# A change to a kernel

A Trainium2 kernel in raw Bass. Each change is traced through the code before it is run; then its result is given, and at the end why.

## The kernel

This version passes the check below. Parts that the changes do not touch are left out, as marked.

~~~python
import itertools
from contextlib import ExitStack
import concourse.bass as bass
from concourse import mybir
F32 = mybir.dt.float32
BF16 = mybir.dt.bfloat16
I16 = mybir.dt.int16
I32 = mybir.dt.int32
ALU = mybir.AluOpType
ACT = mybir.ActivationFunctionType
P = 128
F = 39
D = 32
Q = 4
HID = 64
HALF_HID = HID // 2
FIN1 = 64
CONV2 = 128
B = 2048
TILES = B // P
CHUNKS = 2 * TILES
PAIRS = TILES // 2
PLACES = 32
# ... lines 24 to 26 left out
COLS = Q * SLICE
# ... lines 28 to 30 left out
STEPS = len(PRODUCTS)
LAST = STEPS - 1
FH = -(-F // 2)
SLOT = 32
TOP = F - SLOT
F1A = -(-F // 4)
F1B = -(-TOP // 4)
F1 = F1A + F1B
GS = HID + F
GM = 2 * F
# ... lines 41 to 59 stand in the diff
LEFT, = set(range(1, F // 2 + 1)) - {min((ROTATION[v][g] - ROTATION[u][g]) % F, (ROTATION[u][g] - ROTATION[v][g]) % F)
                                     for u, v in PRODUCTS if v < 4 for g in range(THIRDS)}
ROTATION.append((0, LEFT))
COPIES = len(ROTATION)
AGAIN = max(r for rs in ROTATION for r in rs)
XROWS = F + AGAIN
BANKS = 2
PAIR = [(0, 2), (1, 3)]
RING = 4
AHEAD = 3
NEMB = 2
# ... lines 71 to 83 stand in the diff
        def sem(name):
            return ctx.enter_context(nc.semaphore(name))
        ids_tile = [sb(f"ids_tile{u}", [P, F], I32) for u in range(2)]
        emb = [sb(f"emb{u}", [P, F * D], F32) for u in range(NEMB)]
        turned = sb("turned", [P, 2, PLACES, GS], F32)
        gst = [turned[:, u] for u in range(2)]
        copies = sb("copies", [P, 2 * COPIES - 1, COLS], F32)
        x_copy = [[copies[0:ROWS, 4 * s + u if u < 4 else 8, :] for s in range(2 if u < 4 else 1)] for u in range(COPIES)]
        blocks = sb("blocks", [P, 2 * RING, SLICE], F32)
        xdiag = sb("xdiag", [P, HALF, GM], F32)
        arena = sb("arena", [P, (FH + F1) * 2 * P], F32)
        gram2 = arena[:, 0:FH * 2 * P].rearrange("p (h b) -> p h b", h=FH)
        gram1 = arena[:, FH * 2 * P:].rearrange("p (h b) -> p h b", h=F1)
        weights = sb("weights", [P, N_FIN + N_MLP], F32)
        ends = list(itertools.accumulate([0, FH * CONV2, F1 * FIN1, F1B * FIN1, T1, T1, T1 // P * T2, T1 // P, T2 // P, T2 // P]))
        w_fin2, w_fin1, w_swapped, wt1a, wt1b, wt2, bias1, bias2, wt3 = [weights[:, a:b] for a, b in zip(ends, ends[1:])]
# ... lines 100 to 103 left out
        w_pairs = sb("w_pairs", [P, STEPS, HID + HALF_HID], F32)
        hid_high = sb("hid_high", [P, 512], F32)
        fin_half = sb("fin_half", [FIN1, P], F32)
        z_conv2 = sb("z_conv2", [P, P], F32)
        z_rest = sb("z_rest", [FIN1 + DENSE, P], F32)
        dense_rows = sb("dense_rows", [P, TILES // 4, P], F32)
# ... lines 110 to 132 stand in the diff
        fin = sums[:, 2, :]
        misc = sums[:, 3, :]
        fin_conv2 = fin[:, 0:P]
        fin_final1 = fin[:, P:2 * P]
        outs2 = fin[:, 2 * P:4 * P].rearrange("p (m b) -> p m b", m=T2 // P)
        outs1 = misc[:, :].rearrange("p (m b) -> p m b", m=T1 // P)
        ids_loaded = [sem(f"ids_loaded{u}") for u in range(2)]
        gathered = [[sem(f"gathered{u}_{s}") for s in range(len(PARTS))] for u in range(NEMB)]
# ... lines 141 to 156 stand in the diff
        mlp_loaded = sem("mlp_loaded")
        w_ready = sem("w_ready")
        dense_loaded = sem("dense_loaded")
        cleared = sem("cleared")
        xt_ready = sem("xt_ready")
        spilled_first = [sem(f"spilled_first{u}") for u in range(2)]
        spilled = [sem(f"spilled{u}") for u in range(2)]
# ... lines 164 to 176 left out
        l1_act = sem("l1_act")
        l2_done = sem("l2_done")
        l2_act = sem("l2_act")
# ... lines 180 to 191 stand in the diff
        N_GROUPS = len(GROUPS)
# ... lines 193 to 198 stand in the diff
            return PAIRS_A_CHUNK * chunk + BANKS * t + bank + 1
        def gram_places(k, chunk, j):
            n = GROUPS[j] * Q
            col = k % 2 * HALF * Q + 2 * sum(GROUPS[:j]) * Q + k // 2 * P
            group = hidden[:, j] if chunk == CHUNKS - 1 and j < 2 else gram
            return slice(col, col + 2 * n), group[:, :, 0:n * F].rearrange("p u (b i) -> p i u b", i=F)
        def late(chunk, j):
# ... lines 206 to 231 stand in the diff
                             ).then_inc(ids_loaded[u], 16)
            def spill(p, u, some=range(len(PARTS))):
                tile = 2 * p + u
                if since(tile, 2) and 0 in some:
                    for v in range(COPIES):
                        for k in range(2):
                            if k or len(x_copy[v]) == 2:
# ... lines 239 to 250 stand in the diff
                                     xt[u, 0:AGAIN, :, :].rearrange("f h n -> (f h n)").rearrange("(a b) -> a b", a=16)
                                     ).then_inc(spilled[u], 16)
                    for h in range(2):
                        sp.dma_start(
                            xt[u, part, h, :].rearrange("f (s d) -> s f d", d=D),
                            emb[u][h::2, part.start * D:part.stop * D].rearrange("s (f d) -> s f d", d=D),
# ... lines 257 to 262 stand in the diff
                    sp.wait_ge(spilled[u], 16 * SPILLS * (p + 1))
                for v in LOAD_ORDER:
                    if v in SPILL_AT and k == 1 and chunk // 2 + 1 < TILES and (chunk > 1 or v != SPILL_AT[-1]):
                        spill((chunk // 2 + 1) // 2, 1 - u, [SPILL_AT.index(v)])
                    ahead = len(x_copy[v])
                    if since(chunk, ahead):
# ... lines 269 to 276 stand in the diff
                if chunk == 1:
                    spill(0, 1, [len(PARTS) - 1])
# ... lines 279 to 288 stand in the diff
                    sp.dma_start(weights[:, N_FIN:], layers).then_inc(mlp_loaded, 16)
            sp.wait_ge(y_copied, TILES)
            sp.dma_start(y_out, y_col[:, :]).then_inc(stored, 16)
# ... lines 292 to 321 stand in the diff
                if t == 0 and since(chunk, 2):
                    pe.wait_ge(hid_turned, 2 * chunk - 2)
                for bank in range(BANKS):
                    pe.wait_ge(multiplied, pairs_done(chunk, t, bank))
                    for c in range(2):
                        at = 2 * ((PAIRS_A_CHUNK * k + BANKS * t + bank) % RING) + c
                        mm = nc.tensor.matmul(hidden[64 * c:64 * c + 64, k % 2, bank, :],
                                              w_pairs[0:ROWS, t, bank * HALF_HID:bank * HALF_HID + HID],
                                              blocks[0:ROWS, at, :], start=(t == 0), stop=(t == LAST))
                    mm.then_inc(hid_pairs, 1)
            def gram_group(k, chunk, j):
# ... lines 333 to 339 stand in the diff
                into = gram
                if chunk == CHUNKS - 1 and j < 2:
                    into = hidden[:, j]
                elif chunk == CHUNKS - 1:
                    pe.wait_ge(gram_out, N_GROUPS * chunk)
                    pe.wait_ge(gram2_out, 1)
                elif since(group, 1):
                    pe.wait_ge(gram_out, group)
                for r in range(2 * GROUPS[j]):
                    place = 2 * sum(GROUPS[:j]) + r
                    for half in range(2):
                        rows = slice(64 * half, 64 * half + 64)
                        mm = nc.tensor.matmul(into[0:GS, half, r * GM:(r + 1) * GM],
                                              gst[k // 2][rows, 2 * place + k % 2, :],
                                              xdiag[rows, place, :], start=True, stop=True)
                mm.then_inc(gram_filled, 1)
            def final_sums(tile, u, j):
# ... lines 357 to 365 left out
                for n in range(n_all * j // 3, n_all * (j + 1) // 3):
                    if n < FH:
                        mm = nc.tensor.matmul(fin_conv2, w_fin2[:, n, :], gram2[:, n, cols],
                                              start=(n == 0), stop=(n == FH - 1))
                    else:
                        h = n - FH
                        c = h % 2
                        mm = nc.tensor.matmul(fin_final1[64 * c:64 * c + 64, :], w_fin1[:, h, :],
                                              gram1[:, h, cols], start=(h < 2), stop=(h >= F1 - 2))
                if j == 2:
                    mm.then_inc(fin_done, 1)
            def layer1(tile):
# ... lines 378 to 380 left out
                for m in range(T1 // P):
                    nc.tensor.matmul(outs1[:, m, :], wt1a[:, m * P:(m + 1) * P], z_conv2[:, :],
                                     start=True, stop=False)
                    mm = nc.tensor.matmul(outs1[:, m, :], wt1b[0:FIN1 + DENSE, m * P:(m + 1) * P], z_rest[:, :],
                                          start=False, stop=True)
                mm.then_inc(l1_done, 1)
            def layer2(tile):
                pe.wait_ge(l1_act, tile + 1)
                for m in range(T2 // P):
                    for c in range(T1 // P):
                        mm = nc.tensor.matmul(outs2[:, m, :], wt2[:, c, m * P:(m + 1) * P], act1[:, c, :],
                                              start=(c == 0), stop=(c == T1 // P - 1))
                mm.then_inc(l2_done, 1)
            def layer3(tile):
                pe.wait_ge(l2_act, tile + 1)
                for c in range(T2 // P):
# ... lines 397 to 425 stand in the diff
                    chunk = 4 * p + k
                    for t in range(STEPS):
                        hidden_step(k, chunk, t)
                        if t in (2, 4, 6):
                            j = t // 2 - 1
                            if k or not first:
                                gram_group((k - 1) % 4, chunk - 1, j)
                            if k == 1 and not first:
                                final_sums(2 * p - 1, 1, j)
                            if k == 3:
                                if first and j == 0:
# ... lines 437 to 461 left out
        def _(act):
            def sort_hidden(k, chunk):
                if since(chunk, 1):
                    act.wait_ge(hid_turned, 2 * chunk - 1)
                for bank in range(BANKS):
                    act.wait_ge(hid_pairs, pairs_done(chunk, LAST, bank))
                    for c in range(2):
                        q, other = 2 * c + bank, 2 * c + 1 - bank
                        op = nc.scalar.activation(hid_high[32 * q:32 * q + 32, :],
                                                  hidden[32 * other:32 * other + 32, k % 2, bank, :], ACT.Copy)
                op.then_inc(hid_sorted, 1)
                act.wait_ge(hid_sorted, 2 * chunk + 1)
                for q in (1, 3):
# ... lines 475 to 495 stand in the diff
                    rows = slice(32 * q, 32 * q + 32)
                    op = nc.scalar.activation(
                        xdiag[rows, places, q % 2 * F:(q % 2 + 1) * F],
                        gst[k // 2][rows, 2 * places.start + k % 2:2 * places.stop:2, HID:GS], ACT.Copy)
                op.then_inc(xdiag_ready, 1)
            def gram_copy(k, tile, chunk, j):
                act.wait_ge(gram_filled, N_GROUPS * chunk + j + 1)
                if k % 2 == 0 and j == 0 and since(tile, 2):
                    act.wait_ge(fin_done, tile - 1)
                cols, g = gram_places(k, chunk, j)
                def copy(out, i, rows, last_copy=False):
# ... lines 507 to 512 left out
                for c in range(4):
                    rows = slice(c * SLOT, (c + 1) * SLOT)
                    copy(gram1[rows, 0:len(range(c, F, 4))], slice(c, F, 4), slice(HID, HID + SLOT))
                    rows = slice(c * SLOT, c * SLOT + TOP)
                    copy(gram1[rows, F1A:F1A + len(range(c, TOP, 4))], slice(SLOT + c, F, 4),
                         slice(HID + SLOT, GS), last_copy=(c == 3))
            def fin_half_copy(tile):
                act.wait_ge(fin_done, tile + 1)
                nc.scalar.activation(fin_half[:, :], fin_final1[64:128, :], ACT.Copy).then_inc(fin_half_out, 1)
# ... lines 522 to 531 left out
            def pair_body(p, first):
                for k in range(4):
                    chunk, tile, done = 4 * p + k, 2 * p + k // 2, 2 * p - 2 + k // 2
                    for t in range(STEPS):
                        if t == LAST:
                            sort_hidden(k, chunk)
                            if chunk == CHUNKS - 1:
                                fin_half_copy(TILES - 2)
                        if t in (2, 4, 6) and (k or not first):
                            gram_copy((k - 1) % 4, 2 * p + (k - 1) // 2, chunk - 1, t // 2 - 1)
                        if k % 2 == 0 and not first and t == 4:
                            relu1(done)
                        if k == 1 and not first and t == LAST:
                            fin_half_copy(2 * p - 1)
                        if k == 3 and p < PAIRS - 1 and t == LAST:
                            fin_half_copy(2 * p)
                        if k % 2 == 0 and not first and t == LAST:
# ... lines 549 to 568 stand in the diff
            for p in range(1, PAIRS):
                pair_body(p, False)
            gram_copy(3, TILES - 1, CHUNKS - 1, 0)
            gram_copy(3, TILES - 1, CHUNKS - 1, 1)
            gram_copy(3, TILES - 1, CHUNKS - 1, 2)
            fin_half_copy(TILES - 1)
            relu1(TILES - 1)
            relu2(TILES - 1)
        @block.vector
# ... lines 578 to 589 stand in the diff
                                    emb[u][:, :].rearrange("p (f d) -> p f d", d=D)).then_inc(xt_ready, 1)
            def two_slices(tile, bank):
                return tile[:, :].rearrange("p (c b n) -> p c b n", c=2, b=BANKS)[:, :, bank, :]
            def multiply(p, k, t):
                chunk = 4 * p + k
                u, v = PRODUCTS[t]
                for w in (u, v):
                    if COPY_USES[w][0] == t:
                        dve.wait_ge(copied[w][k % len(x_copy[w])], loads_done(w, 2 * p + k // 2, k % 2))
                for bank in range(BANKS):
                    n = PAIRS_A_CHUNK * k + BANKS * t + bank
                    if since(chunk, 1) or n >= RING:
                        dve.wait_ge(hid_pairs, pairs_done(chunk, t, bank) - RING)
                    at = 2 * (n % RING)
                    a, b = x_copy[u][k % len(x_copy[u])], x_copy[v][k % len(x_copy[v])]
                    if chunk >= CHUNKS - 2:
                        op = nc.vector.tensor_tensor(blocks[0:ROWS, at:at + 2, :], two_slices(a, bank),
                                                     two_slices(b, bank), ALU.mult)
                    else:
                        for c, q in enumerate(PAIR[bank]):
                            cols = slice(q * SLICE, (q + 1) * SLICE)
                            op = nc.vector.tensor_tensor(blocks[0:ROWS, at + c, :], a[:, cols], b[:, cols], ALU.mult)
                    op.then_inc(multiplied, 1)
            def copy_gram2(chunk, j):
# ... lines 614 to 616 left out
                nc.vector.tensor_copy(gram2[HID:P, 0:FH - 1, cols].rearrange("p h (u b) -> p h u b", u=2),
                                      g[0:HID, 1:F:2]).then_inc(gram2_out, 1)
# ... lines 619 to 623 left out
            def turn_hidden(k, chunk):
                for high in (1, 0):
# ... lines 626 to 629 left out
                    nc.vector.transpose(gst[k // 2][:, k % 2::2, high * HALF_HID:high * HALF_HID + HALF_HID],
                                        source.rearrange("p (r d) -> p r d", d=D)).then_inc(hid_turned, 1)
            def final_copy(tile):
                dve.wait_ge(fin_half_out, tile + 1)
                nc.vector.tensor_tensor(z_rest[0:FIN1, :], fin_final1[0:FIN1, :], fin_half[:, :],
                                        ALU.add).then_inc(fin_out, 1)
                nc.vector.tensor_scalar(z_conv2[:, :], fin_conv2, 1.0, None, ALU.mult).then_inc(fin_out, 1)
                at = tile % 4 * 32
# ... lines 638 to 643 left out
            nc.vector.memset(arena[:, (FH - 1) * 2 * P:], 0.0).then_inc(cleared, 1)
            dve.wait_ge(hot_in_loaded, 16)
            nc.vector.tensor_copy(hot_narrow, hot_in).then_inc(hot_cast, 1)
            nc.vector.memset(x_copy[4][0], 0.0).then_inc(cleared, 1)
            dve.wait_ge(w1_loaded, 32)
# ... lines 649 to 678 stand in the diff
                                        ALU.add).then_inc(fin_weights, 1)
            def pair_body(p, first, last_pair):
                for k in range(4):
                    done = 2 * p - 2 + k // 2
                    for t in range(STEPS):
                        if t == 0 and (k or not first):
                            turn_hidden((k - 1) % 4, 4 * p + k - 1)
                        of, step = (k, t + AHEAD) if t + AHEAD < STEPS else (k + 1, t + AHEAD - STEPS)
                        if step == 0 and of % 2 == 0 and not (last_pair and of == 4):
                            turn_x(p + of // 4, of // 2 % 2)
                        if not (last_pair and of == 4):
                            multiply(p, of, step)
                        if t == 1 and k % 2 == 0 and not first:
                            final_copy(done)
                        if t == 3 and k % 2 and not first:
# ... lines 694 to 707 stand in the diff
                pair_body(p, False, False)
            pair_body(PAIRS - 1, False, True)
            copy_gram2(CHUNKS - 2, N_GROUPS - 1)
            turn_hidden(3, CHUNKS - 1)
            final_copy(TILES - 2)
            copy_gram2(CHUNKS - 1, 0)
            copy_gram2(CHUNKS - 1, 1)
            relu(TILES - 2, l1_done, [outs1[:, m, :] for m in range(T1 // P)], bias1, act1, l1_act)
            copy_gram2(CHUNKS - 1, 2)
            relu(TILES - 2, l2_done, [outs2[:, m, :] for m in range(T2 // P)], bias2, act2, l2_act)
            y_copy(TILES - 2)
            final_copy(TILES - 1)
            y_copy(TILES - 1)
def layouts(W1, W2, W_top1, b_top1, W_top2, b_top2, W_top3, dense):
# ... lines 722 to 730 stand in the diff
            for i in range(F):
                a, b = (i + ROTATION[u][g]) % F, (i + ROTATION[v][g]) % F
                for side, row in enumerate([w1[a, b], w1[b, a]][0:1 if a == b else 2]):
                    pairs[side, THIRDS * i + g, t, 0:HID] = row[0:HID]
                    pairs[side, THIRDS * i + g, t, HID:] = row[0:HALF_HID]
    fin2 = np.zeros((FH, P, CONV2), "float32")
    fin2.reshape(FH * P, CONV2)[0:F * HID] = W2
    fin1 = np.zeros((P, F1, FIN1), "float32")
    swapped = np.zeros((P, F1B, FIN1), "float32")
    w1_fin = w1[:, :, HID:]
    for c in range(4):
        n, n_top = len(range(c, F, 4)), len(range(c, TOP, 4))
        fin1[c * SLOT:(c + 1) * SLOT, 0:n] = w1_fin[c::4, 0:SLOT].transpose(1, 0, 2)
        fin1[c * SLOT:c * SLOT + TOP, F1A:F1A + n_top] = w1_fin[SLOT + c::4, SLOT:F].transpose(1, 0, 2)
        swapped[c * SLOT:(c + 1) * SLOT, 0:n_top] = w1_fin[0:SLOT, SLOT + c::4]
    finals = np.concatenate([fin2.transpose(1, 0, 2).reshape(P, -1), fin1.reshape(P, -1), swapped.reshape(P, -1)], 1)
    top1 = np.zeros((2, P, T1), "float32")
    top1[0] = W_top1[FIN1:FIN1 + CONV2]
    top1[1, 0:FIN1] = W_top1[0:FIN1]
    top1[1, FIN1:FIN1 + DENSE] = W_top1[FIN1 + CONV2:]
    layers = np.concatenate([top1[0], top1[1], W_top2.reshape(T1 // P, P, T2).transpose(1, 0, 2).reshape(P, -1),
# ... lines 752 to 758 stand in the diff
    import concourse.bacc as bacc
# ... lines 760 to 766 stand in the diff
         for n, a in arrays.items()}
# ... lines 768 to 775 stand in the diff
    return out.reshape(B, 1)
~~~

## The check

Each version is built for the chip and then run in the instruction-level simulator with its race detector on. The run must end, and the outputs must be finite and agree with the reference within bounds. A version can fail by a data race, a semaphore race, a deadlock, NaN or inf, wrong values, a read of memory that it has not written, or a refusal by the build. The simulator fills memory that was never written with NaN and refuses most reads of bytes that still belong to an earlier tile.

## Change 1, to the kernel above

~~~diff
--- before.py
+++ after.py
@@ -41,19 +41,20 @@
 GROUPS = [3, 3, 2]
 SPREAD = 2 * sum(GROUPS[:2])
 DENSE = 16
-PARTS = [slice(0, 19), slice(19, 32), slice(32, F)]
-HOT = [26, 28, 29, 34, 35, 36]
+HOT = [0, 4, 10, 13, 16, 26, 28, 29, 34, 35, 36, 3, 5, 8, 9, 12, 18, 20, 21, 22]
+ORDER = HOT + [f for f in range(F) if f not in HOT]
 N_HOT = len(HOT)
-HOT_ROWS = 1000
+N_HOT_1000 = 11
 HOT_P = 125
-HOT_C = HOT_ROWS // HOT_P
-HOT_TILES = TILES - 1
-HOT_IDS = HOT_TILES * P
-N_FIRST = 3
-BANK_TILES = 5
-HOT_BANKS = HOT_TILES // BANK_TILES
-HOT_PLACE = [0, 2, 1, 2, 1, 2][:N_HOT]
-HOT_DONE = [N_HOT - HOT_PLACE[::-1].index(u) for u in range(2)]
+HOT_C = [8 if n < N_HOT_1000 else 10 for n in range(N_HOT)]
+ONES_BEFORE = [2 * c for c in itertools.accumulate([0] + HOT_C)]
+HALF_B = B // 2
+LOOKUPS = 2 * N_HOT
+INDICES = 4
+TABLES = 5
+PART_WORDS = 3 * max(HOT_C) * D
+KEPT = N_HOT // 2
+PARTS = [slice(0, N_HOT), slice(N_HOT, 32), slice(32, F)]
 T1 = 512
 T2 = 256
 ROTATION = [(0, 0, 0), (1, 2, 5), (4, 10, 12), (15, 19, 18)]
@@ -71,13 +72,11 @@
 COPY_USES = [[t for t, uv in enumerate(PRODUCTS) if u in uv] for u in range(COPIES)]
 LOAD_ORDER = sorted(range(COPIES), key=lambda u: COPY_USES[u][0])
 SPILL_AT = [LOAD_ORDER[1], LOAD_ORDER[3], LOAD_ORDER[4]]
-def hot_ids_of(n):
-    return B if n < N_FIRST else HOT_IDS
 def since(count, first):
     return count >= first
 N_FIN = FH * CONV2 + F1 * FIN1 + F1B * FIN1
 N_MLP = 2 * T1 + T1 // P * T2 + T1 // P + 2 * (T2 // P)
-def build(nc, dense, ids, hot_ids, hot_rows, tables, pairs, finals, layers, xt, hot_t, y_out):
+def build(nc, dense, ids, hot_ids, hot_rows, stack_c, tables, pairs, finals, layers, xt, hot_t, hot_kept_rows, y_out):
     with ExitStack() as ctx:
         def sb(name, shape, dt):
             return ctx.enter_context(nc.sbuf_tensor(name, shape, dt))
@@ -110,23 +109,23 @@
         act1 = sb("act1", [P, T1 // P, P], F32)
         act2 = sb("act2", [P, T2 // P, P], F32)
         y_col = sb("y_col", [P, TILES], F32)
-        looked_up = sb("looked_up", [P, HOT_TILES, N_HOT, D], F32)
-        row_number = sb("row_number", [P, HOT_C], F32)
+        rows = sb("rows", [P, 2, TILES, 2, D], F32)
+        row_number = sb("row_number", [P, 18], F32)
+        stack = sb("stack", [P, D], BF16)
         w_mirrored = xdiag[:, :, :].rearrange("p a b -> p (a b)")[0:ROWS, 0:STEPS * (HID + HALF_HID)].rearrange("p (t k) -> p t k", t=STEPS)
-        part = N_HOT * HOT_C * D
-        hot_table = weights[0:HOT_P, 0:3 * part].rearrange("p (s n) -> p s n", s=3)
-        upper = weights[0:HOT_P, 0:3 * part].bitcast(BF16).rearrange("p (s n c d h) -> p s n c d h", s=3, n=N_HOT, c=HOT_C, h=2)
-        upper = upper[:, :, :, :, :, 1]
+        hot_table = [weights[0:HOT_P, n % TABLES * PART_WORDS:n % TABLES * PART_WORDS + 3 * HOT_C[n] * D].rearrange("p (s n) -> p s n", s=3)
+                     for n in range(N_HOT)]
+        upper = [weights[0:HOT_P, n % TABLES * PART_WORDS:n % TABLES * PART_WORDS + 3 * HOT_C[n] * D].bitcast(BF16).rearrange(
+            "p (s c d h) -> p s c d h", s=3, c=HOT_C[n], h=2)[:, :, :, :, 1] for n in range(N_HOT)]
         some = blocks[:, :, :].rearrange("p a b -> p (a b)").bitcast(I16)
-        hot_index = [some[0:HOT_P, n % 4 * B:n % 4 * B + hot_ids_of(n)] for n in range(N_HOT)]
-        ones_places = [copies[0:HOT_P, 0:4, :].rearrange("p a b -> p (a b)"),
-                       copies[0:HOT_P, 4:8, :].rearrange("p a b -> p (a b)"), arena[0:HOT_P, :]]
-        hot_ones = [ones_places[place].bitcast(BF16)[:, 0:HOT_C * hot_ids_of(n)].rearrange("p (c n) -> p c n", c=HOT_C)
-                    for n, place in enumerate(HOT_PLACE)]
-        hot_in = act2[0:N_HOT * TILES, 0, :].bitcast(I32)
-        hot_narrow = act2[0:N_HOT * TILES, 1, :].bitcast(I16)[:, 0:P]
-        hot_sum = act1[:, :, :].rearrange("p a b -> p (a b)")[:, 0:HOT_TILES * D].rearrange(
-            "p (b t d) -> p b t d", b=HOT_BANKS, d=D)
+        hot_index = [some[0:HOT_P, n % INDICES * B:(n % INDICES + 1) * B] for n in range(N_HOT)]
+        turned_words = turned[:, :, :, :].rearrange("p u r f -> p (u r f)")
+        ones_places = [arena[0:HOT_P, :], copies[0:HOT_P, 4:8, :].rearrange("p a b -> p (a b)"), turned_words[0:HOT_P, :]]
+        hot_ones = [ones_places[j % 3][:, 0:HOT_C[j // 2] * HALF_B // 2].bitcast(BF16).rearrange("p (c n) -> p c n", c=HOT_C[j // 2])
+                    for j in range(LOOKUPS)]
+        hot_in = turned_words[:, 0:N_HOT * TILES].bitcast(I32)
+        hot_narrow = turned_words[:, N_HOT * TILES:2 * N_HOT * TILES].bitcast(I16)[:, 0:N_HOT * TILES]
+        staged = [act1[:, :, :].rearrange("p a b -> p (a b)").bitcast(BF16)[0:3 * D, :], hid_high[0:3 * D, :].bitcast(BF16)]
         hidden = ctx.enter_context(nc.psum_tensor("hidden", [P, 2, BANKS, 512], F32))
         sums = ctx.enter_context(nc.psum_tensor("sums", [P, 4, 512], F32))
         gram = sums[:, 0:2, :]
@@ -141,16 +140,17 @@
         hot_in_loaded = sem("hot_in_loaded")
         hot_cast = sem("hot_cast")
         hot_stored = sem("hot_stored")
-        hot_loaded = sem("hot_loaded")
-        hot_index_loaded = [sem(f"hot_index_loaded{n}") for n in range(N_HOT)]
+        hot_consts_loaded = sem("hot_consts_loaded")
+        hot_table_loaded = [sem(f"hot_table_loaded{n}") for n in range(TABLES)]
+        hot_index_loaded = [sem(f"hot_index_loaded{n}") for n in range(INDICES)]
         hot_split = sem("hot_split")
         ones_ready = sem("ones_ready")
+        hot_looked = sem("hot_looked")
+        hot_staged = sem("hot_staged")
         hot_summed = sem("hot_summed")
         hot_copied = sem("hot_copied")
-        hot_added = sem("hot_added")
-        hot_ready = sem("hot_ready")
-        placed = sem("placed")
-        first_placed = sem("first_placed")
+        hot_kept = [sem(f"hot_kept{m}") for m in range(2)]
+        hot_rows_loaded = [sem(f"hot_rows_loaded{u}") for u in range(2)]
         w1_loaded = sem("w1_loaded")
         fin_loaded = sem("fin_loaded")
         fin_weights = sem("fin_weights")
@@ -180,12 +180,6 @@
         y_done = sem("y_done")
         y_copied = sem("y_copied")
         stored = sem("stored")
-        def hot_banks(n):
-            place = hidden[:, :, :, :].rearrange("p u b c -> p (u b) c") if n % 2 == 0 else sums
-            return place[:, 0:HOT_BANKS, 0:BANK_TILES * 3 * D].rearrange("p b (t s d) -> p b t s d", s=3, d=D)
-        def first_rows(n):
-            place = hidden[:, 1, 0, :] if n % 2 == 0 else sums[:, HOT_BANKS - 1, :]
-            return place[:, BANK_TILES * 3 * D:BANK_TILES * 3 * D + D]
         ids_t = ids.rearrange("(t p) f -> t p f", p=P)
         block = ctx.enter_context(nc.Block())
         SPILLS = 2 * len(PARTS) - 1
@@ -193,6 +187,7 @@
         PAIRS_A_CHUNK = STEPS * BANKS
         PAIRS_A_TILE = 2 * PAIRS_A_CHUNK
         GATHERS = F - N_HOT
+        FIRST_AT = 16
         BURST = 3
         LEAD = 6
         def pairs_done(chunk, t, bank):
@@ -206,26 +201,38 @@
             return chunk == CHUNKS - 1 or chunk == CHUNKS - 2 and j == N_GROUPS - 1
         def gathers(tile, s):
             part = PARTS[s]
-            each = len([f for f in range(part.start, part.stop) if f not in HOT])
-            first = len([f for f in range(part.start, part.stop) if f not in HOT[:N_FIRST]])
-            return each * (tile // 2 + 1) + (first - each if tile % 2 == 0 else 0)
+            return (part.stop - part.start) * (tile // 2 + 1)
+        def hot_loads(tile):
+            return tile // 2 + tile % 2
         def loads_done(u, tile, k):
             return 16 * len(ROTATION[u]) * (tile + 1 if len(x_copy[u]) == 2 else 2 * tile + k + 1)
         @block.sync
         def _(sp):
             sp.dma_start(ids_tile[0][:, :], ids_t[0]).then_inc(ids_loaded[0], 16)
-            sp.dma_start(hot_in, hot_ids.rearrange("n (t p) -> (n t) p", p=P)).then_inc(hot_in_loaded, 16)
+            sp.dma_start(hot_in, hot_ids.rearrange("n b -> (n b)").rearrange("(p t) -> p t", p=P)).then_inc(hot_in_loaded, 16)
             sp.dma_start(w_pairs[0:ROWS, :, :], pairs[0]).then_inc(w1_loaded, 16)
             sp.dma_start(w_mirrored, pairs[1]).then_inc(w1_loaded, 16)
             sp.wait_ge(hot_cast, 1)
-            sp.dma_start(hot_t.rearrange("n (t p) -> (n t) p", p=P), hot_narrow).then_inc(hot_stored, 16)
+            sp.dma_start(hot_t.rearrange("n b -> (n b)").rearrange("(p t) -> p t", p=P), hot_narrow).then_inc(hot_stored, 16)
             sp.wait_ge(hot_stored, 16)
-            for n in range(N_HOT):
-                if n >= 4:
-                    sp.wait_ge(ones_ready, HOT_C * (n - 3))
-                sp.dma_start(hot_index[n], hot_t[n, B - hot_ids_of(n):].partition_broadcast(HOT_P)).then_inc(hot_index_loaded[n], 16)
-                if n == 3:
-                    sp.dma_start(ids_tile[1][:, :], ids_t[1]).then_inc(ids_loaded[1], 16)
+            def index(n):
+                if n >= INDICES:
+                    sp.wait_ge(ones_ready, ONES_BEFORE[n - INDICES + 1])
+                sp.dma_start(hot_index[n], hot_t[n].partition_broadcast(HOT_P)).then_inc(hot_index_loaded[n % INDICES], 16)
+            def keep(m):
+                sp.wait_ge(hot_copied, 4 * (m + 1))
+                sp.dma_start(hot_kept_rows[:, :, 2 * m * D:2 * (m + 1) * D].rearrange("t p n -> p t n"),
+                             rows[:, m % 2].rearrange("p t a d -> p t (a d)")).then_inc(hot_kept[m % 2], 16)
+            def load_hot_rows(tile):
+                u = tile % 2
+                if since(tile, 2):
+                    sp.wait_ge(xt_ready, tile - 1)
+                    sp.wait_ge(spilled_first[u], 16 * 2 * (tile // 2))
+                    sp.wait_ge(spilled[u], 16 * SPILLS * (tile // 2))
+                else:
+                    for m in range(2):
+                        sp.wait_ge(hot_kept[m], 16 * KEPT // 2)
+                sp.dma_start(emb[u][:, 0:N_HOT * D], hot_kept_rows[tile]).then_inc(hot_rows_loaded[u], 16)
             def next_ids(p, u):
                 sp.wait_ge(gathered[u][len(PARTS) - 1], 16 * gathers(2 * p + u, len(PARTS) - 1))
                 sp.dma_start(ids_tile[u][:, :], ids_t[bass.ds(2 * p + 2 + u, 1)].rearrange("o p f -> (o p) f")
@@ -239,12 +246,10 @@
                                 sp.wait_ge(copied[v][k % len(x_copy[v])], loads_done(v, tile - 2, k))
                 for s in some:
                     part = PARTS[s]
-                    sp.wait_ge(gathered[u][s], 16 * gathers(tile, s))
-                    if s == 1:
-                        if tile:
-                            sp.wait_ge(placed, tile)
-                        else:
-                            sp.wait_ge(first_placed, N_FIRST)
+                    if s or tile == 0:
+                        sp.wait_ge(gathered[u][s], 16 * gathers(tile, s))
+                    else:
+                        sp.wait_ge(hot_rows_loaded[u], 16 * hot_loads(tile))
                     if s == len(PARTS) - 1:
                         sp.wait_ge(spilled_first[u], 16 * 2 * (p + 1))
                         sp.dma_start(xt[u, F:F + AGAIN, :, :].rearrange("f h n -> (f h n)").rearrange("(a b) -> a b", a=16),
@@ -257,6 +262,8 @@
                         ).then_inc(spilled[u] if s else spilled_first[u], 16)
                 if tile + 2 < TILES and len(PARTS) - 1 in some:
                     next_ids(p, u)
+                if tile and tile + 1 < TILES and len(PARTS) - 1 in some:
+                    load_hot_rows(tile + 1)
             def load_copies(p, u, k):
                 chunk = 4 * p + 2 * u + k
                 if k == 0:
@@ -269,8 +276,8 @@
                         sp.wait_ge(multiplied, pairs_done(chunk - ahead, COPY_USES[v][-1], BANKS - 1))
                     elif v == 4:
                         sp.wait_ge(cleared, 3)
-                    else:
-                        sp.wait_ge(hot_summed, HOT_DONE[chunk])
+                    elif chunk == 1:
+                        sp.wait_ge(hot_looked, LOOKUPS - 2)
                     for g, r in enumerate(ROTATION[v]):
                         sp.dma_start(x_copy[v][k % ahead][g::THIRDS, :],
                                      xt[u, r:r + F, k, :]).then_inc(copied[v][k % ahead], 16)
@@ -279,10 +286,22 @@
             for tile in range(TILES):
                 p, u = tile // 2, tile % 2
                 if tile == 0:
-                    spill(p, u)
-                load_copies(p, u, 0)
+                    for n in range(N_HOT):
+                        index(n)
+                        if n == 1:
+                            sp.dma_start(ids_tile[1][:, :], ids_t[1]).then_inc(ids_loaded[1], 16)
+                        if n == FIRST_AT:
+                            spill(p, u)
+                            load_copies(p, u, 0)
+                        if n % 2 and n >= 7:
+                            keep((n - 7) // 2)
+                    for m in range(KEPT - 3, KEPT):
+                        keep(m)
+                    load_hot_rows(1)
+                else:
+                    load_copies(p, u, 0)
                 if tile == 1:
-                    sp.wait_ge(hot_summed, N_HOT)
+                    sp.wait_ge(hot_looked, LOOKUPS)
                     sp.dma_start(weights[:, 0:N_FIN], finals).then_inc(fin_loaded, 16)
                 load_copies(p, u, 1)
                 if tile == 1:
@@ -292,30 +311,29 @@
             sp.wait_ge(stored, 16)
         @block.gpsimd
         def _(pool):
-            def look_up(u, first=False, during=None):
-                at = 0
-                for f in range(F):
-                    if f in (HOT[:N_FIRST] if first else HOT):
-                        continue
-                    if during is not None and at and at % BURST == 0:
+            def look_up(u, features, during=None, step=0):
+                for at, f in enumerate(features):
+                    if at % BURST == 0 and during is not None and at:
                         done = pairs_done(2 * during, 0, 0) + at * PAIRS_A_TILE // GATHERS - LEAD
                         if done > 0:
                             pool.wait_ge(hid_pairs, done)
-                    at += 1
+                    if at % BURST == 0 and during is None and step + at:
+                        pool.wait_ge(hot_looked, step + at // BURST * 2)
                     s = [part.start <= f < part.stop for part in PARTS].index(True)
                     pool.indirect_dma_start(
                         out=emb[u][:, f * D:(f + 1) * D], out_offset=None, in_=tables[f],
                         in_offset=bass.IndirectOffsetOnAxis(ap=ids_tile[u][:, f:f + 1], axis=0),
                     ).then_inc(gathered[u][s], 16)
-            for u in range(2):
-                pool.wait_ge(ids_loaded[u], 16)
-                look_up(u, u == 0)
+            pool.wait_ge(ids_loaded[0], 16)
+            look_up(0, range(F))
+            pool.wait_ge(ids_loaded[1], 16)
+            look_up(1, range(N_HOT, F), step=2 * -(-F // BURST))
             for p in range(PAIRS - 1):
                 for u in range(2):
                     pool.wait_ge(ids_loaded[u], 16 * (p + 2))
                     pool.wait_ge(xt_ready, 2 * p + u + 1)
                     pool.wait_ge(spilled[u], 16 * SPILLS * (p + 1))
-                    look_up(u, during=2 * p + u)
+                    look_up(u, range(N_HOT, F), during=2 * p + u)
         @block.tensor
         def _(pe):
             def hidden_step(k, chunk, t):
@@ -333,7 +351,7 @@
                 if j == 0:
                     pe.wait_ge(hid_turned, 2 * chunk + 2)
                     if chunk == 0:
-                        pe.wait_ge(hot_ready, N_HOT)
+                        pe.wait_ge(hot_copied, LOOKUPS)
                 if j in (0, 2):
                     pe.wait_ge(xdiag_ready, 2 * chunk + 1 + j // 2)
                 group = N_GROUPS * chunk + j
@@ -397,29 +415,33 @@
                     mm = nc.tensor.matmul(misc[:, 0:1], act2[:, c, :], wt3[:, c:c + 1],
                                           start=(c == 0), stop=(c == T2 // P - 1))
                 mm.then_inc(y_done, 1)
-            def look_up(n):
-                if n >= 2:
-                    pe.wait_ge(hot_ready, n - 1)
-                    pe.wait_ge(first_placed, min(n - 1, N_FIRST))
-                if n == 0:
-                    pe.wait_ge(hot_split, 2)
-                pe.wait_ge(ones_ready, HOT_C * (n + 1))
-                banks = hot_banks(n)
-                skip = hot_ids_of(n) - HOT_IDS
-                for t in range(HOT_TILES):
-                    for c in range(HOT_C):
-                        mm = nc.tensor.matmul(banks[:, t // BANK_TILES, t % BANK_TILES],
-                                              hot_ones[n][:, c, skip + t * P:skip + (t + 1) * P],
-                                              upper[:, :, n, c, :], start=(c == 0), stop=(c == HOT_C - 1))
-                for c in range(HOT_C if skip else 0):
-                    for s in range(3):
-                        mm = nc.tensor.matmul(first_rows(n), hot_ones[n][:, c, 0:P], upper[:, s, n, c, :],
-                                              start=(c == 0 and s == 0), stop=(c == HOT_C - 1 and s == 2))
+            def look_up(j):
+                n = j // 2
+                if j >= 2:
+                    pe.wait_ge(hot_staged, j - 1)
+                if j % 2 == 0:
+                    pe.wait_ge(hot_split, 2 * (n + 1))
+                pe.wait_ge(ones_ready, ONES_BEFORE[n] + HOT_C[n] * (j % 2 + 1))
+                for c in range(HOT_C[n]):
+                    for bank in range(BANKS):
+                        mm = nc.tensor.matmul(hidden[0:3 * D, j % 2, bank, :], upper[n][:, :, c, :],
+                                              hot_ones[j][:, c, bank * 512:(bank + 1) * 512],
+                                              start=(c == 0), stop=(c == HOT_C[n] - 1))
+                mm.then_inc(hot_looked, 1)
+            def add_parts(j):
+                pe.wait_ge(hot_staged, j + 1)
+                if j >= 4:
+                    pe.wait_ge(hot_copied, j - 3)
+                for t in range(TILES // 2):
+                    mm = nc.tensor.matmul(sums[:, j % 4, t * D:(t + 1) * D], staged[j % 2][:, t * P:(t + 1) * P],
+                                          stack[0:3 * D, :], start=True, stop=True)
                 mm.then_inc(hot_summed, 1)
-            for n in range(N_HOT):
-                look_up(n)
-            pe.wait_ge(hot_ready, N_HOT - 1)
-            pe.wait_ge(first_placed, N_FIRST)
+            pe.wait_ge(hot_consts_loaded, 32)
+            for j in range(LOOKUPS):
+                look_up(j)
+                if j:
+                    add_parts(j - 1)
+            add_parts(LOOKUPS - 1)
             pe.wait_ge(w_ready, 1)
             def pair_body(p, first):
                 for k in range(4):
@@ -475,21 +497,10 @@
                     rows = slice(32 * q, 32 * q + 32)
                     op = nc.scalar.activation(hidden[rows, k % 2, 0, :], hidden[rows, k % 2, 1, :], ACT.Copy)
                 op.then_inc(hid_sorted, 1)
-            def place(tile):
-                rows = emb[tile % 2][:, :].rearrange("p (f d) -> p f d", d=D)
-                for n in range(N_HOT):
-                    if n and HOT[n] == HOT[n - 1] + 1:
-                        continue
-                    end = next(m for m in range(n + 1, N_HOT + 1) if m == N_HOT or HOT[m] != HOT[n] + m - n)
-                    op = nc.scalar.activation(rows[:, HOT[n]:HOT[n] + end - n, :], looked_up[:, tile - 1, n:end, :], ACT.Copy)
-                op.then_inc(placed, 1)
             def spread_x(k, tile, chunk, part):
                 places = slice(0, SPREAD) if part == 0 else slice(SPREAD, HALF)
                 if part == 0 and k % 2 == 0:
                     act.wait_ge(xt_ready, tile + 1)
-                    if tile + 2 < TILES:
-                        act.wait_ge(spilled[tile % 2], 16 * SPILLS * (tile // 2 + 1))
-                        place(tile + 2)
                 if since(chunk, 1):
                     act.wait_ge(gram_filled, N_GROUPS * (chunk - 1) + 2 + part)
                 for q in range(Q):
@@ -549,20 +560,33 @@
                             relu2(done)
                         if t in (4, 6):
                             spread_x(k, tile, chunk, t // 2 - 2)
-            act.dma_start(row_number[:, :], hot_rows).then_inc(hot_loaded, 16)
-            for n, f in enumerate(HOT):
-                act.dma_start(hot_table[:, 0, n * HOT_C * D:(n + 1) * HOT_C * D],
-                              tables[f].rearrange("(p c) d -> p (c d)", c=HOT_C)).then_inc(hot_loaded, 16)
+            act.dma_start(row_number[:, :], hot_rows).then_inc(hot_consts_loaded, 16)
+            act.dma_start(stack[:, :], stack_c).then_inc(hot_consts_loaded, 16)
+            def load_table(n):
+                act.dma_start(hot_table[n][:, 0, :], tables[n].rearrange("(p c) d -> p (c d)", c=HOT_C[n])).then_inc(hot_table_loaded[n % TABLES], 16)
+            def stage(j):
+                act.wait_ge(hot_looked, j + 1)
+                if j >= 2:
+                    act.wait_ge(hot_summed, j - 1)
+                nc.scalar.activation(staged[j % 2].rearrange("p (b c) -> p b c", b=BANKS), hidden[0:3 * D, j % 2, :, :],
+                                     ACT.Copy).then_inc(hot_staged, 1)
+            def copy_rows(j):
+                n, h = j // 2, j % 2
+                act.wait_ge(hot_summed, j + 1)
+                if n >= 4 and n % 2 == 0 and h == 0:
+                    act.wait_ge(hot_kept[n // 2 % 2], 16 * (n // 4))
+                nc.scalar.activation(rows[:, n // 2 % 2, h * TILES // 2:(h + 1) * TILES // 2, n % 2, :],
+                                     sums[:, j % 4, 0:TILES // 2 * D].rearrange("p (t d) -> p t d", d=D), ACT.Copy).then_inc(hot_copied, 1)
+            for n in range(TABLES):
+                load_table(n)
             act.dma_start(dense_rows[:, :, :], dense).then_inc(dense_loaded, 16)
-            for n in range(N_HOT):
-                act.wait_ge(hot_summed, n + 1)
-                if n < N_FIRST:
-                    nc.scalar.activation(emb[0][:, HOT[n] * D:(HOT[n] + 1) * D], first_rows(n), ACT.Copy).then_inc(first_placed, 1)
-                if n:
-                    act.wait_ge(hot_ready, n)
-                nc.scalar.activation(hot_sum, hot_banks(n)[:, :, :, 2, :], ACT.Copy).then_inc(hot_copied, 1)
-            act.wait_ge(hot_ready, N_HOT)
-            place(1)
+            for j in range(LOOKUPS):
+                stage(j)
+                if j:
+                    copy_rows(j - 1)
+                if j % 2 and j // 2 + TABLES < N_HOT:
+                    load_table(j // 2 + TABLES)
+            copy_rows(LOOKUPS - 1)
             act.wait_ge(cleared, 3)
             pair_body(0, True)
             act.wait_ge(mlp_loaded, 16)
@@ -578,12 +602,11 @@
         def _(dve):
             def turn_x(p, u):
                 tile = 2 * p + u
-                for s, part in enumerate(PARTS):
-                    dve.wait_ge(gathered[u][s], 16 * gathers(tile, s))
-                if tile:
-                    dve.wait_ge(placed, tile)
-                else:
-                    dve.wait_ge(first_placed, N_FIRST)
+                for s in range(len(PARTS)):
+                    if s or tile == 0:
+                        dve.wait_ge(gathered[u][s], 16 * gathers(tile, s))
+                    else:
+                        dve.wait_ge(hot_rows_loaded[u], 16 * hot_loads(tile))
                 if since(tile, 2):
                     dve.wait_ge(gram_filled, 2 * N_GROUPS * (tile - 1))
                 nc.vector.transpose(gst[u][:, :, HID:GS].rearrange("p r f -> p f r"),
@@ -649,30 +672,32 @@
             nc.vector.tensor_tensor(w_pairs[0:ROWS, :, :], w_pairs[0:ROWS, :, :], w_mirrored, ALU.add).then_inc(w_ready, 1)
             dve.wait_ge(w_ready, 1)
             nc.vector.memset(xdiag[:, :, :], 0.0).then_inc(cleared, 1)
-            dve.wait_ge(hot_loaded, 16 * (N_HOT + 1))
-            flat = upper.rearrange("p s n c d -> p s (n c d)")
-            nc.vector.tensor_tensor(hot_table[:, 1], hot_table[:, 0], flat[:, 0], ALU.subtract).then_inc(hot_split, 1)
-            dve.wait_ge(hot_split, 1)
-            nc.vector.tensor_tensor(hot_table[:, 2], hot_table[:, 1], flat[:, 1], ALU.subtract).then_inc(hot_split, 1)
-            def indices_to_ones(n):
-                dve.wait_ge(hot_index_loaded[n], 16)
-                for c in range(HOT_C):
-                    nc.vector.tensor_scalar(hot_ones[n][:, c, :], hot_index[n], row_number[0:HOT_P, c:c + 1], None,
-                                            ALU.is_equal).then_inc(ones_ready, 1)
-            def add_parts(n):
-                dve.wait_ge(hot_copied, n + 1)
-                banks = hot_banks(n)
-                nc.vector.tensor_tensor(hot_sum, banks[:, :, :, 1, :], hot_sum, ALU.add).then_inc(hot_added, 1)
-                dve.wait_ge(hot_added, n + 1)
-                nc.vector.tensor_tensor(looked_up[:, :, n, :].rearrange("p (b t) d -> p b t d", b=HOT_BANKS),
-                                        banks[:, :, :, 0, :], hot_sum, ALU.add).then_inc(hot_ready, 1)
+            def split(n):
+                dve.wait_ge(hot_table_loaded[n % TABLES], 16 * (n // TABLES + 1))
+                if n >= TABLES:
+                    dve.wait_ge(hot_looked, 2 * (n - TABLES + 1))
+                flat = upper[n].rearrange("p s c d -> p s (c d)")
+                nc.vector.tensor_tensor(hot_table[n][:, 1], hot_table[n][:, 0], flat[:, 0], ALU.subtract).then_inc(hot_split, 1)
+                dve.wait_ge(hot_split, 2 * n + 1)
+                nc.vector.tensor_tensor(hot_table[n][:, 2], hot_table[n][:, 1], flat[:, 1], ALU.subtract).then_inc(hot_split, 1)
+            def indices_to_ones(j):
+                n, h = j // 2, j % 2
+                if h == 0:
+                    dve.wait_ge(hot_index_loaded[n % INDICES], 16 * (n // INDICES + 1))
+                if j >= 3:
+                    dve.wait_ge(hot_looked, j - 2)
+                at = 0 if HOT_C[n] == 8 else 8
+                for c in range(HOT_C[n]):
+                    nc.vector.tensor_scalar(hot_ones[j][:, c, :], hot_index[n][:, h * HALF_B:(h + 1) * HALF_B],
+                                            row_number[0:HOT_P, at + c:at + c + 1], None, ALU.is_equal).then_inc(ones_ready, 1)
             dve.wait_ge(cleared, 3)
-            for n in range(3):
-                indices_to_ones(n)
-            for n in range(3, N_HOT):
-                add_parts(n - 3)
-                dve.wait_ge(hot_summed, n - 1)
-                indices_to_ones(n)
+            dve.wait_ge(hot_consts_loaded, 32)
+            split(0)
+            split(1)
+            for j in range(LOOKUPS):
+                indices_to_ones(j)
+                if j % 2 and j // 2 + 2 < N_HOT:
+                    split(j // 2 + 2)
             def add_swapped():
                 dve.wait_ge(fin_loaded, 16)
                 nc.vector.tensor_tensor(w_fin1[:, F1A - F1B:F1A, :], w_fin1[:, F1A - F1B:F1A, :], w_swapped[:, :, :],
@@ -694,14 +719,12 @@
                             y_copy(done)
                         if t == 0 and k == 3 and first:
                             add_swapped()
+            dve.wait_ge(ones_ready, ONES_BEFORE[N_HOT])
+            for t in range(2):
+                multiply(0, 0, t)
+            dve.wait_ge(hot_looked, LOOKUPS - 1)
             turn_x(0, 0)
-            dve.wait_ge(ones_ready, HOT_C * N_HOT)
-            for n in range(N_HOT - 3, N_HOT - 1):
-                add_parts(n)
-            for t in range(AHEAD):
-                multiply(0, 0, t)
-                if t == 1:
-                    add_parts(N_HOT - 1)
+            multiply(0, 0, 2)
             dve.wait_ge(dense_loaded, 16)
             pair_body(0, True, False)
             for p in range(1, PAIRS - 1):
@@ -722,9 +745,13 @@
     import numpy as np
     order = [32 * (2 * h + q) + 2 * (2 * sum(GROUPS[:j]) + r) + k for k in range(2) for j in range(len(GROUPS))
              for h in range(2) for r in range(2 * GROUPS[j]) for q in range(2)]
-    numbers = np.full((P, HOT_C), -1, "float32")
-    numbers[0:HOT_P] = np.arange(HOT_ROWS).reshape(HOT_P, HOT_C)
-    w1 = W1.reshape(F, F, HID + FIN1)
+    numbers = np.full((P, 18), -1, "float32")
+    for at, c in (0, 8), (8, 10):
+        numbers[0:HOT_P, at:at + c] = np.arange(HOT_P * c).reshape(HOT_P, c)
+    stack = np.zeros((P, D), "bfloat16")
+    stack[0:3 * D] = np.tile(np.eye(D), (3, 1))
+    w1 = W1.reshape(F, F, HID + FIN1)[ORDER][:, ORDER]
+    W2 = W2.reshape(F, HID, CONV2)[ORDER].reshape(F * HID, CONV2)
     pairs = np.zeros((2, ROWS, STEPS, HID + HALF_HID), "float32")
     for t, (u, v) in enumerate(PRODUCTS):
         for g in range(min(len(ROTATION[u]), len(ROTATION[v]))):
@@ -752,7 +779,7 @@
                              b_top1.reshape(-1, P).T, b_top2.reshape(-1, P).T, W_top3.reshape(-1, P).T], 1)
     rows = np.zeros((4, SLOT, TILES // 4, P), "float32")
     rows[:, 0:DENSE] = dense.reshape(TILES // 4, 4, P, DENSE)[:, :, order].transpose(1, 3, 0, 2)
-    return order, {"hot_rows": numbers, "pairs": pairs, "finals": np.ascontiguousarray(finals),
+    return order, {"hot_rows": numbers, "stack": stack, "pairs": pairs, "finals": np.ascontiguousarray(finals),
                    "layers": np.ascontiguousarray(layers), "dense_rows": rows.reshape(P, TILES // 4, P)}
 def kernel(**inputs):
     import numpy as np
@@ -760,7 +787,8 @@
     from concourse.bass_utils import run_bass_kernel_spmd
     nc = bacc.Bacc("TRN2", target_bir_lowering=False, num_devices=1)
     order, arrays = layouts(*[np.asarray(inputs[n]) for n in ["L0_rec_W1", "L0_rec_W2", "W_top1", "b_top1", "W_top2", "b_top2", "W_top3", "dense_ctx"]])
-    arrays |= {n: np.ascontiguousarray(inputs[n]) for n in ["ids", *[f"tbl_{f}" for f in range(F)]]}
+    arrays |= {f"tbl_{f}": np.ascontiguousarray(inputs[f"tbl_{f}"]) for f in range(F)}
+    arrays["ids"] = np.ascontiguousarray(inputs["ids"][:, ORDER])
     arrays["hot_ids"] = np.ascontiguousarray(inputs["ids"][:, HOT].T)
     arrays = {f"in_{n}": a for n, a in arrays.items()}
     d = {n: nc.dram_tensor(n, a.shape, mybir.dt.from_np(a.dtype), kind="ExternalInput").ap()
@@ -768,8 +796,9 @@
     y = nc.dram_tensor("out_y", (P, TILES), F32, kind="ExternalOutput").ap()
     xt = nc.dram_tensor("xt", (2, XROWS, 2, SAMPLES * D), F32, kind="Internal").ap()
     hot_t = nc.dram_tensor("hot_t", (N_HOT, B), I16, kind="Internal").ap()
-    build(nc, d["in_dense_rows"], d["in_ids"], d["in_hot_ids"], d["in_hot_rows"], [d[f"in_tbl_{f}"] for f in range(F)],
-          d["in_pairs"], d["in_finals"], d["in_layers"], xt, hot_t, y)
+    hot_kept_rows = nc.dram_tensor("hot_kept_rows", (TILES, P, N_HOT * D), F32, kind="Internal").ap()
+    build(nc, d["in_dense_rows"], d["in_ids"], d["in_hot_ids"], d["in_hot_rows"], d["in_stack"], [d[f"in_tbl_{f}"] for f in ORDER],
+          d["in_pairs"], d["in_finals"], d["in_layers"], xt, hot_t, hot_kept_rows, y)
     r = run_bass_kernel_spmd(nc, [arrays], core_ids=[0])
     out = np.empty((TILES, P), "float32")
     out[:, order] = np.asarray(r.results[0]["out_y"]).T
~~~

### Trace

1. The hunks in order:
   - Constants: 20 hot features first in `ORDER`; `HOT_C` is 8 (11 tables) or 10 (9); 5 table slots, 4 index slots; `PARTS` of 20, 12 and 7.
   - SBUF: `rows`, `row_number` of 18 columns and `stack` come in; `looked_up` goes. Views of `weights`, `blocks`, `arena`, `copies[4:8]`, `turned`, `act1` and `hid_high` change.
   - Semaphores are renamed, and the PSUM helpers go.
   - Sync: `index`, `keep`, `load_hot_rows`, and new waits in `spill` and `load_copies`.
   - Pool: pacing on `hot_looked`; only features 20 to 38 are gathered after tile 0.
   - PE: `look_up(j)` into `hidden`, `add_parts(j)` into `sums`.
   - ACT: `stage`, `copy_rows`, `load_table`; `place` goes.
   - DVE: `split`, `indices_to_ones(j)`, a new start order.
   - Host: permuted ids, tables, W1 and W2.

2. Sizes. Table slots: 5*960 = 4800 words of `weights`. N_FIN = 2560+768+128 = 3456 and N_MLP = 1024+1024+4+4 = 2056, so 5512 exist. Indices need 4*2048 = 8192 I16, or 4096 words, which `blocks` holds at 512 words a slice. Ones need at most 10*512 = 5120 words; `arena` has 8192, `copies[4:8]` 8192, `turned` 64*103 = 6592. `hot_in` takes 320 words and `hot_narrow` lies in words 320 to 639 of `turned`; 128*320 = 20*2048. Each `staged` has 1024 bf16, matching two banks. `rows` takes 8192 B against 11520 B removed, so space does not grow.

3. Does the ones buffer destroy the cleared part of `arena`? The memset starts at word 19*256 = 4864; ten-column ones reach 5119. That is `gram2` h=19 only. Partitions 64 to 127 there stand for feature 39, whose `fin2` rows are zero because 39*64 = 2496 of 2560 are filled. The bf16 pairs read as fp32 are finite (0x3f803f80 at most), so the product is 0. `gram1` starts at word 5120 and keeps its zeros.

4. Index ring. `index(4)` waits `ONES_BEFORE[1]` = 16, exactly feature 0's two halves. `index(16)` waits `ONES_BEFORE[13]`; `index(19)` waits `ONES_BEFORE[16]`. DVE waits `16 * (n // INDICES + 1)`: 16, then 32, finally 80 for n=19. The slot's previous load was awaited before its ones, so no two loads share a semaphore in flight. `hot_narrow` is read by the store; the first write of ones over `turned` is j=2, after `hot_index_loaded[1]`, which follows `hot_stored`.

5. Table ring. `load_table(5)` comes after `stage(1)`, which waited `hot_looked` 2, so both look-ups of table 0 are done. `split(5)` waits table count 32 and `hot_looked` 2. The last, `split(19)`, waits 64 and `hot_looked` 30. The second subtraction waits `2 * n + 1`, so the same-engine read is ordered, as the Trainium skill's page on VectorE requires. `look_up(0)` waits `hot_split` 2, and `look_up(38)` waits 40; both counts are reached.

6. PE and ACT rings. `look_up(j)` reuses `hidden[:, j%2]` after `hot_staged` j-1, meaning stage j-2. `stage(j)` reuses `staged` after `hot_summed` j-1, meaning sum j-2. `add_parts(j)` reuses bank j%4 after `hot_copied` j-3, meaning copy j-4. At j=39 these are 38, 38 and 36. `copy_rows(j-1)` needs `add_parts(j-1)`, which follows `look_up(j)` and needs stage j-1 and, from `add_parts(4)` on, the earlier copy j-5; no cycle. ACT and PE touch different banks at these points, so the bank × quadrant rule of the Trainium skill's page on PSUM is kept.

7. Values. The stationary `[125, 3, 32]` gives 96 output rows, with a moving `[125, 512]`. Each bank is one group over c: c=0 starts, the last c stops, banks interleaved but distinct. One-hot selection returns exact bf16 parts, so rounding in `staged` loses nothing. `stack` of three identities sums the parts. Each `start=True` in one `sums` bank clears bits, not data, and nothing there accumulates later. Tile number h*8+t matches `copy_rows`. Is the three-dimensional stationary pattern legal? It has one partition dimension and element steps 2 and C*64; the ISA's 4-D operand layout carries it. This is the less familiar operand form.

8. `rows` and DRAM. `keep(m)` waits `hot_copied` 4(m+1). Copy n=4 waits `hot_kept[0]` 16; n=6 waits `hot_kept[1]` 16; n=18 waits `hot_kept[1]` 64 (m=1,3,5,7). `load_hot_rows(1)` waits 80 on both, five keeps each. Every DRAM byte is written before it is read.

9. Can SP block the cycle at n=16? `spill(0, 0)` needs all 39 gathers; the last burst (at=36) waits `hot_looked` 24. SP has issued indices 0 to 16 and keeps 0 to 4. ACT first blocks at `copy_rows(28)`, which needs keep 5. By then `stage(29)` has run, so `hot_looked` passed 24. The spill finishes, and n=17 issues `keep(5)`. For tile 1 the bursts wait 26 to 38, all at most 40. No deadlock.

10. Start-up overlap. Chunk 0 copies write `copies[0:4]` and `copies[8]`, never ones. Chunk 1 waits `hot_looked` 38; the last ones in `copies[4:8]` are j=37. `turn_x(0, 0)` waits 39; the last in `turned` is j=38. `multiply(0,0,0)` overwrites `blocks` after `ones_ready` 356 = 2*(88+90). `multiply` at t=2 needs `hid_pairs` 1 and then 2, which PE supplies after its look-ups without needing later DVE work. `arena` is written by gram copies only after `hot_copied` 40. `hid_high` is rewritten after ACT saw `hot_summed` 40. `finals` overwrite `weights` after `hot_looked` 40.

11. Steady state. `hot_loads` gives 1, 1, 2, 2 for tiles 1 to 4, and 8 for tile 15. `load_hot_rows(2)` waits `xt_ready` 1, `spilled_first[0]` 32, `spilled[0]` 80: both readers of the old columns are done. `load_hot_rows(3)` sits in tile 2's last spill, during tile 1's second chunk, and waits `xt_ready` 2. `turn_x` of tile 1 needs copies and hot rows issued earlier, so it arrives. Pool writes only columns from 640 up, disjoint from this DMA. `next_ids` follows waits on gathered parts 1 and 2, and on part 0 at tile 0.

12. Removed `place`: its consumers in `spill` and `turn_x` now wait `hot_rows_loaded`, or `gathered` at tile 0. No wait on `placed`, `first_placed` or `hot_ready` is left in printed code. `rows` is shadowed only by locals of nested functions. Host side: ids, tables, both W1 axes and W2 blocks all use `ORDER`; `hot_ids` uses `HOT`, agreeing with `tables[n]`. Table lengths of 1000 and 1250 are input facts not printed.

13. Nothing found breaks. The riskiest new access is the ones buffer over `turned` and `copies`, closed by `dve.wait_ge(hot_looked, LOOKUPS - 1)` and `sp.wait_ge(hot_looked, LOOKUPS - 2)`. Residual doubt rests on the stationary pattern and the table lengths. The forecast is a pass.

Verdict before the run: it passes the check (chance of passing: 82 in 100).

### Result

The version was refused by the build.

~~~text
AssertionError: matmul: the stationary operand (lhsT) lowers to [[11024, 125], [512, 3], [2, 32]], which must be a [K, M] pattern with exactly one free dimension (got 3 dims including the partition dim); slice or rearrange lhsT so its free dims merge (the compiler back end: "RHS AP can only have one free dimension")
  line 800, in kernel: build(nc, d["in_dense_rows"], d["in_ids"], d["in_hot_ids"], d["in_hot_rows"], d["in_stack"], [d[f"in_tbl_{f}"] for f in ORDER],
  line 337, in build: @block.tensor
  line 441, in _: look_up(j)
  line 427, in look_up: mm = nc.tensor.matmul(hidden[0:3 * D, j % 2, bank, :], upper[n][:, :, c, :],
~~~

## Trying a fix

The build says that the stationary operand lowers to `[[11024, 125], [512, 3], [2, 32]]`, where only one free dimension is allowed. Change 1 passes `upper[n][:, :, c, :]` as stationary. `weights` has 5512 words a partition, hence 11024 bf16. With `HOT_C[n]` = 8 the part `s` steps 8*32*2 = 512, and `d` steps 2 over 32 elements, so the two cannot merge. Step 7 accepted this form from the 4-D layout. The repair must make `s` step 64: store each table as `(c s d)`, so one `c` holds 96 elements at step 2. The load and both subtractions must follow that layout. Splitting the product by `s` instead would triple the matmuls. The stationary operand in `add_parts` has one free dimension already.

~~~diff
--- before.py
+++ after.py
@@ -114,8 +114,8 @@
         stack = sb("stack", [P, D], BF16)
         w_mirrored = xdiag[:, :, :].rearrange("p a b -> p (a b)")[0:ROWS, 0:STEPS * (HID + HALF_HID)].rearrange("p (t k) -> p t k", t=STEPS)
-        hot_table = [weights[0:HOT_P, n % TABLES * PART_WORDS:n % TABLES * PART_WORDS + 3 * HOT_C[n] * D].rearrange("p (s n) -> p s n", s=3)
+        hot_table = [weights[0:HOT_P, n % TABLES * PART_WORDS:n % TABLES * PART_WORDS + 3 * HOT_C[n] * D].rearrange("p (c s d) -> p s c d", s=3, c=HOT_C[n])
                      for n in range(N_HOT)]
         upper = [weights[0:HOT_P, n % TABLES * PART_WORDS:n % TABLES * PART_WORDS + 3 * HOT_C[n] * D].bitcast(BF16).rearrange(
-            "p (s c d h) -> p s c d h", s=3, c=HOT_C[n], h=2)[:, :, :, :, 1] for n in range(N_HOT)]
+            "p (c m h) -> p c m h", c=HOT_C[n], h=2)[:, :, :, 1] for n in range(N_HOT)]
         some = blocks[:, :, :].rearrange("p a b -> p (a b)").bitcast(I16)
         hot_index = [some[0:HOT_P, n % INDICES * B:(n % INDICES + 1) * B] for n in range(N_HOT)]
@@ -425,5 +425,5 @@
                 for c in range(HOT_C[n]):
                     for bank in range(BANKS):
-                        mm = nc.tensor.matmul(hidden[0:3 * D, j % 2, bank, :], upper[n][:, :, c, :],
+                        mm = nc.tensor.matmul(hidden[0:3 * D, j % 2, bank, :], upper[n][:, c, :],
                                               hot_ones[j][:, c, bank * 512:(bank + 1) * 512],
                                               start=(c == 0), stop=(c == HOT_C[n] - 1))
@@ -564,5 +564,5 @@
             act.dma_start(stack[:, :], stack_c).then_inc(hot_consts_loaded, 16)
             def load_table(n):
-                act.dma_start(hot_table[n][:, 0, :], tables[n].rearrange("(p c) d -> p (c d)", c=HOT_C[n])).then_inc(hot_table_loaded[n % TABLES], 16)
+                act.dma_start(hot_table[n][:, 0], tables[n].rearrange("(p c) d -> p c d", c=HOT_C[n])).then_inc(hot_table_loaded[n % TABLES], 16)
             def stage(j):
                 act.wait_ge(hot_looked, j + 1)
@@ -677,8 +677,7 @@
                 if n >= TABLES:
                     dve.wait_ge(hot_looked, 2 * (n - TABLES + 1))
-                flat = upper[n].rearrange("p s c d -> p s (c d)")
-                nc.vector.tensor_tensor(hot_table[n][:, 1], hot_table[n][:, 0], flat[:, 0], ALU.subtract).then_inc(hot_split, 1)
+                nc.vector.tensor_tensor(hot_table[n][:, 1], hot_table[n][:, 0], upper[n][:, :, 0:D], ALU.subtract).then_inc(hot_split, 1)
                 dve.wait_ge(hot_split, 2 * n + 1)
-                nc.vector.tensor_tensor(hot_table[n][:, 2], hot_table[n][:, 1], flat[:, 1], ALU.subtract).then_inc(hot_split, 1)
+                nc.vector.tensor_tensor(hot_table[n][:, 2], hot_table[n][:, 1], upper[n][:, :, D:2 * D], ALU.subtract).then_inc(hot_split, 1)
             def indices_to_ones(j):
                 n, h = j // 2, j % 2
~~~

The stationary operand becomes 125 partitions by 96 elements at step 2, which is one free dimension. Output row `s * 32 + d` is unchanged, so `stack` still sums the right parts, and each slot keeps its size and waits. The load and subtractions now use patterns of partition, `c` and `d`, which should build. The main risk is a second fault that the build refusal hid, since nothing after this matmul has been run; the synchronisation as traced looks sound. Chance of passing: 80 in 100.

The patched version passed the check.

The run confirms that the one-dimension form of `upper[n][:, c, :]` builds and that the new layout gives right values; the patched version was not run on a chip. The patch cures the fault. It gives up the unbroken rows of each part: the destination of `load_table` and the fp32 operands of both subtractions are now runs of `D` words. Three products over `s` in `look_up` would be another place to mend. No run tested a hunk alone.

## Why change 1 failed

The rule comes from the assertion, which quotes the compiler back end: without `perf_mode=DoubleRow`, as here, a matmul's stationary operand may have one free dimension only. Two free dimensions count as one when the outer step equals the inner step times the inner count. Before the change nothing put this to the test: `upper[:, :, n, c, :]` was the moving operand, and the stationary one, a slice of `hot_ones`, had one free dimension.

On a chip. The build refuses this version, so no program exists and nothing reaches a chip.

The trace in hindsight. Step 7 went wrong. It asked "Is the three-dimensional stationary pattern legal?", found the steps 2 and C*64, and closed with "the ISA's 4-D operand layout carries it". That layout describes operands in general. It was taken as permission for `lhsT` without asking for a rule specific to the stationary side.

The printed code gave the warning. The removed call had `upper` third, as `rhs`, while the new call has it second, and the other printed stationary operands, such as `w_fin2[:, n, :]` or `staged[j % 2][:, t * P:(t + 1) * P]`, have one free dimension. Comparing C*64 with 2*32 was possible from the step's own numbers.

Step 13's "Nothing found breaks" falls with it, though it kept the pattern as residual doubt. Step 7's account of part order and sums holds, and the patched version keeps it.

To carry over. When a change gives a matmul without `perf_mode=DoubleRow` a new stationary operand, for instance by moving a view over from the moving side, write its access pattern as [step, count] pairs and check that all free dims merge into one, as they do when the outer step equals inner step times inner count.
